# A change to a kernel

A Trainium2 kernel in Tile for eight cores. Each change is traced through the code before it is run; then its result is given, and at the end why.

## The inputs

From the reference program:

~~~python
kernel_name = 'mk_early_fusion_d1_tok_img512_r4_da2184'
~~~

The reference program's inputs, by name, type and shape, before any split over the cores:

~~~text
x: bfloat16 [16, 3, 224, 224]
txt: bfloat16 [16, 128, 128]
L0_tok_W: bfloat16 [128, 2352]
L0_tok_b: bfloat16 [128]
L0_tok_class_token: bfloat16 [1, 128]
L0_tok_pos_embed: bfloat16 [65, 128]
L0_attn_Wqk: bfloat16 [128, 256]
L0_attn_bqk: bfloat16 [256]
L0_attn_lepe_w: bfloat16 [128, 1, 3]
L0_attn_lepe_b: bfloat16 [128]
L0_ffn_gate_w: bfloat16 [8, 128]
L0_ffn_biases: bfloat16 [8]
L0_ffn_w1: bfloat16 [8, 128, 256]
L0_ffn_w3: bfloat16 [8, 128, 256]
L0_ffn_w2: bfloat16 [8, 256, 128]
L0_ffn_sw1: bfloat16 [128, 256]
L0_ffn_sw3: bfloat16 [128, 256]
L0_ffn_sw2: bfloat16 [256, 128]
~~~

## The kernel

This version passes the check below.

~~~python
import ml_dtypes
import numpy as np
from concourse import bass, mybir
from concourse.libnrt import PhysicalAddress, get_dma_mask_from_physical, physical_to_logical_core_id
BF = mybir.dt.bfloat16
F32 = mybir.dt.float32
ACT = mybir.ActivationFunctionType
ALU = mybir.AluOpType
ENG = mybir.EngineType
D = (0, 1, 0, 0, 2)
CH = ((0, 226), (226, 386))
TOK = (6, 7)
ORDER = (
    "G.8.1.0 G.5.0.1 G.0.1.2 G.6.1.3 TH..0. S.5.0. U.8.1.4 G.1.0.5 S.0.1. G.7.0.1 S.1.0. U.8.0.2 S.8.1. "
    "G.2.1.5 S.6.1. CT..0.0 H.8.1. S.7.0. L.0.0.3 CC..0. L.1.0.4 C.8.0. T.8.1. X.0.0. G.0.0.1 S.2.1. G.1.1.0 "
    "G.8.0.2 X.1.0. S.0.0. U.0.0.5 U.0.1.3 S.8.0. G.2.0.1 H.0.0. U.1.0.4 S.1.1. P.8.0. U.1.1.2 H.0.1. S.2.0. "
    "G.4.0.0 G.7.1.5 H.1.0. C.1.1. T.0.0. G.6.0.1 S.7.1. P.1.1. X.2.0. G.4.1.3 S.4.0. T.8.0. G.3.0.2 S.6.0. "
    "X.3.0. U.2.0.4 T.1.1. S.3.0. U.3.0.5 X.4.0. G.3.1.0 C.2.0. T.0.1. U.4.0.1 X.5.0. C.3.0. U.4.1.2 P.2.0. "
    "U.2.1.4 H.4.0. T.1.0. S.3.1. U.5.0.5 C.2.1. X.6.0. U.5.1.0 T.4.0. X.7.0. S.4.1. P.3.0. U.6.0.1 H.5.0. "
    "U.3.1.4 U.7.0.3 C.3.1. H.6.0. T.2.0. T.5.0. P.2.1. T.3.0. H.7.0. U.7.1.5 T.6.0. P.3.1. H.4.1. C.7.1. "
    "G.5.1.4 T.7.0. S.5.1. T.2.1. T.4.1. EA..0. P.7.1. U.6.1.1 T.3.1. H.5.1. TA..0.3 H.6.1. YA..0. T.5.1. "
    "T.7.1. EB..0. T.6.1. TB..0. YB..0."
)
N = 193
NP = 194
NT = 2 * N
def input_shard_spec():
    ax = ("core_a", "core_b", "hbm")
    return {"x": (ax, None, None, None), "txt": (ax, None, None)}
def _chip(arm):
    first = int(arm) % 128 // 8 * 8
    return range(first, first + 8)
def _root_of(arm):
    rank = arm.logical % 8
    zero = arm.logical - rank
    return rank, next(p for p in _chip(arm) if physical_to_logical_core_id(p, arm.node_id_4) == zero)
def _tables():
    inv = 1.0 / 10000.0 ** (np.arange(8) / 8.0)
    ang = np.outer(np.arange(N), inv)
    cos, sin = np.cos(ang), np.sin(ang)
    cp = np.arange(128)
    s, h, j = cp // 64, (cp // 8) % 8, cp % 8
    sgn = np.where(s == 0, -1.0, 1.0)[:, None]
    cosT, sinT = cos[:, j].T, sin[:, j].T * sgn
    mask = (h[:, None] == (cp // 16)[None, :]).astype(np.float64)
    jj = np.arange(64) % 8
    ctab = np.zeros((128, 6, 64))
    for z, rows in enumerate((slice(65, 193), slice(0, 65))):
        n = len(cos[rows])
        ctab[:n, 3 * z] = cos[rows][:, jj]
        ctab[:n, 3 * z + 1] = -sin[rows][:, jj]
        ctab[:n, 3 * z + 2] = sin[rows][:, jj]
    f = lambda cols: np.concatenate(cols, 1).astype(ml_dtypes.bfloat16)
    return f([ctab.reshape(128, 384)]), f([mask, cosT, sinT])
def kernel(tc, ins, outs):
    nc = tc.nc
    out = outs[0]
    groups = [list(range(8))]
    t1, t2 = _tables()
    t1_d = nc.inline_tensor(t1, name="t1")
    t2_d = nc.inline_tensor(t2, name="t2")
    with (
        tc.tile_pool(name="sb", bufs=1) as sp,
        tc.tile_pool(name="wk", bufs=3) as wp,
        tc.tile_pool(name="ps", bufs=6, space=bass.MemoryType.PSUM) as pp,
        tc.tile_pool(name="po", bufs=1, space=bass.MemoryType.PSUM) as po,
        tc.manual_schedule(engines={ENG.PE, ENG.Activation, ENG.DVE, ENG.Pool, ENG.SP}),
    ):
        def bank(shape, dt=F32, nm="bk"):
            return pp.tile(list(shape), dt, name=nm, tag="bk")
        def sb(shape, dt, nm):
            return sp.tile(list(shape), dt, name=nm)
        nc.scalar.preload_act_table_set("natural_log_exp_and_others")
        txt = sb([128, 256], BF, "txt")
        nc.sync.dma_start(out=txt[:], in_=ins["txt"].rearrange("b (p t) c -> (b p) (t c)", t=2))
        W = sb([128, 2352], BF, "W")
        nc.scalar.dma_start(out=W[:], in_=ins["L0_tok_W"][:, :])
        X = sb([84, 4160], BF, "X")
        Wqk = sb([128, 256], BF, "Wqk")
        def load_x(eng, b, c):
            eng.dma_start(
                out=X[c * 28:(c + 1) * 28, b * 2048:(b + 1) * 2048].rearrange("p (h w) -> p h w", w=256),
                in_=bass.AP(ins["x"], (b * 3 + c) * 50176 - 32 * b, [[224, 28], [6272, 8], [1, 256]]),
            )
        load_x(nc.sync, 0, 0)
        load_x(nc.scalar, 0, 1)
        load_x(nc.sync, 0, 2)
        nc.scalar.dma_start(out=Wqk[:], in_=ins["L0_attn_Wqk"][:, :])
        load_x(nc.sync, 1, 0)
        load_x(nc.sync, 1, 1)
        load_x(nc.sync, 1, 2)
        T1 = sb([128, 384], BF, "T1")
        nc.sync.dma_start(out=T1[:], in_=t1_d[:, :])
        T2 = sb([128, 514], BF, "T2")
        nc.sync.dma_start(out=T2[:], in_=t2_d[:, :])
        w1 = sb([128, 9, 256], BF, "w1")
        w3 = sb([128, 9, 256], BF, "w3")
        w2 = sb([128, 9, 2, 128], BF, "w2")
        nc.sync.dma_start(out=w1[:, 8], in_=ins["L0_ffn_sw1"][:, :])
        nc.sync.dma_start(out=w3[:, 8], in_=ins["L0_ffn_sw3"][:, :])
        nc.sync.dma_start(out=w2[:, 8], in_=ins["L0_ffn_sw2"].rearrange("(p t) d -> p t d", t=2))
        nc.sync.dma_start(out=w1[:, 0:8], in_=ins["L0_ffn_w1"][:].rearrange("e d h -> d e h"))
        nc.sync.dma_start(out=w3[:, 0:8], in_=ins["L0_ffn_w3"][:].rearrange("e d h -> d e h"))
        nc.sync.dma_start(out=w2[:, 0:8], in_=ins["L0_ffn_w2"][:].rearrange("e (p t) d -> p e t d", t=2))
        idf = sb([128, 128], F32, "idf")
        nc.gpsimd.memset(idf[:], 0.0)
        nc.gpsimd.affine_select(
            out=idf[:], in_=idf[:], pattern=[[-1, 128]], compare_op=ALU.not_equal, fill=1.0, base=0, channel_multiplier=1
        )
        onesm = sb([128, 128], BF, "onesm")
        nc.vector.memset(onesm[:], 1.0 / 128.0)
        zer = sb([128, 512], BF, "zer")
        nc.vector.memset(zer[:].bitcast(F32), 0.0)
        bqk = sb([2, 256], BF, "bqk")
        nc.vector.memset(bqk[:], 1.0)
        idb = sb([128, 128], BF, "idb")
        nc.vector.tensor_copy(idb[:], idf[:])
        cen = sb([128, 128], BF, "cen")
        nc.vector.tensor_tensor(cen[:], idb[:], onesm[:], ALU.subtract)
        swp = sb([128, 128], BF, "swp")
        nc.vector.tensor_copy(swp[:, 0:64], idb[:, 64:128])
        nc.vector.tensor_copy(swp[:, 64:128], idb[:, 0:64])
        ones = sb([128, 512], BF, "ones")
        nc.vector.memset(ones[:], 1.0)
        epsL = sb([128, 1], F32, "epsL")
        nc.vector.memset(epsL[:], 1e-5)
        epsD = sb([128, 1], F32, "epsD")
        nc.vector.memset(epsD[:], N * 1e-6)
        onef = sb([1, 1], F32, "onef")
        nc.vector.memset(onef[:], 1.0)
        neg1 = sb([128, 1], F32, "neg1")
        nc.vector.memset(neg1[:], -1.0)
        nc.gpsimd.dma_start(out=bqk[0:1], in_=ins["L0_attn_bqk"][:].unsqueeze(0))
        rows = sb([75, 128], BF, "rows")
        lbr = sb([1, 128], BF, "lbr")
        nc.gpsimd.dma_start(out=lbr[:], in_=ins["L0_attn_lepe_b"][:].unsqueeze(0))
        nc.gpsimd.dma_start(out=rows[65:66], in_=ins["L0_tok_b"][:].unsqueeze(0))
        nc.gpsimd.dma_start(out=rows[66:67], in_=ins["L0_tok_class_token"][:, :])
        nc.gpsimd.dma_start(out=rows[0:65], in_=ins["L0_tok_pos_embed"][:, :])
        nc.gpsimd.dma_start(out=rows[67:75], in_=ins["L0_ffn_gate_w"][:, :])
        lw = sb([128, 3], BF, "lw")
        nc.gpsimd.dma_start(out=lw[:], in_=ins["L0_attn_lepe_w"].rearrange("c o k -> c (o k)"))
        gb = sb([97, 8], BF, "gb")
        nc.gpsimd.dma_start(out=gb[:], in_=ins["L0_ffn_biases"][:].unsqueeze(0).broadcast_to([97, 8]))
        lwf = sb([128, 3], F32, "lwf")
        dg = sb([128, 3, 128], BF, "dg")
        mask, cosT, sinT = T2[:, 0:128], T2[:, 128:128 + N], T2[:, 321:321 + N]
        ctab = T1[:].rearrange("p (k f) -> p k f", k=6)
        A = lambda dt, nm: sb([128, 2, NP], dt, nm)
        hT, hTb, hc, sq, lnv, rstd = A(F32, "hT"), A(BF, "hTb"), A(F32, "hc"), A(BF, "sq"), A(F32, "lnv"), A(F32, "rstd")
        xlo, xn, xnb, qe, q, qc, qs = A(BF, "xlo"), A(F32, "xn"), A(BF, "xnb"), A(F32, "qe"), A(BF, "q"), A(BF, "qc"), A(BF, "qs")
        h2b, hc2, sq2 = A(BF, "h2b"), A(F32, "hc2"), A(BF, "sq2")
        ln2, rs2 = A(F32, "ln2"), A(F32, "rs2")
        lnd, rec, md0, att = sb([97, 4, 8], F32, "lnd"), sb([97, 4, 8], F32, "rec"), sb([128, 2, 8], BF, "md0"), sb([97, 2, 2, 128], BF, "att")
        for a in (q, qc, qs):
            nc.gpsimd.memset(a[:, :, N:NP], 1.0)
        x2, h2 = sb([128, 2, N], BF, "x2f"), sb([128, 2, N], F32, "h2f")
        recv = [sb([128, 8, 256], BF, f"recv{b}") for b in range(2)]
        yos = [po.tile([128, 512], F32, name=f"yo{b}") for b in range(2)]
        yof = yos[0][:]
        yts = [yos[i][:, 0:hi - lo] for i, (lo, hi) in enumerate(CH)]
        rows_ = [(hi - lo) // 2 for lo, hi in CH]
        yo1 = yos[0][:rows_[1], 0:256].rearrange("p (i d) -> p i d", i=2)
        kvp = yos[1][:, 0:256].rearrange("p (b d) -> p b d", b=2)
        Wq = sb([128, 128], BF, "Wq")
        bq = sb([2, 128], BF, "bq")
        Wk = Wqk[:, 128:256].rearrange("p (h s j) -> p s h j", s=2, j=8)
        bk = bqk[:, 128:256].rearrange("p (h s j) -> p s h j", s=2, j=8)
        def dummy(k, n=512):
            for _ in range(k):
                nc.tensor.matmul(yof[:, :n], lhsT=onesm[:], rhs=zer[:, :n], start=True, stop=True)
        def ln_a(lo, hi):
            n = hi - lo
            sl = slice(lo, hi)
            cm = bank([128, 2, 2, n], nm="cm")
            nc.tensor.matmul(cm[:, 0], lhsT=cen[:], rhs=hTb[:, :, sl], start=True, stop=True)
            nc.tensor.matmul(cm[:, 1], lhsT=onesm[:], rhs=hTb[:, :, sl], start=True, stop=True)
            nc.scalar.activation(sq[:, :, sl], cm[:, 0], ACT.Square)
            return cm[:, 1]
        def ln_b(lo, hi):
            sl = slice(lo, hi)
            vp = bank([128, 2, hi - lo], nm="vp")
            nc.tensor.matmul(vp[:], lhsT=onesm[:], rhs=sq[:, :, sl], start=True, stop=True)
            nc.scalar.activation(lnv[:, :, sl], vp[:], ACT.Ln, bias=epsL[:])
        def ln_c(lo, hi):
            sl = slice(lo, hi)
            nc.scalar.activation(rstd[:, :, sl], lnv[:, :, sl], ACT.Exp, scale=-0.5)
        def centre(lo, hi, src, mp):
            sl = slice(lo, hi)
            nc.vector.tensor_tensor(hc[:, :, sl], src[:, :, sl], mp, ALU.subtract)
        def biases(n):
            kp = bank([128, 2, 128], nm="kp")
            qp = bank([128, 2, n], nm="qp")
            for b in range(2):
                nc.tensor.matmul(kp[:n, b], lhsT=ones[0:2, :n], rhs=bk, start=b == 0, stop=False, skip_group_check=True)
            nc.tensor.matmul(qp[:], lhsT=bq[:], rhs=ones[0:2, 0:2 * n].rearrange("p (b n) -> p b n", b=2), start=True, stop=False, skip_group_check=True)
            return kp, qp
        def norm(lo, hi):
            sl = slice(lo, hi)
            nc.vector.tensor_tensor(xnb[:, :, sl], hc[:, :, sl], rstd[:, :, sl], ALU.mult)
            nc.gpsimd.tensor_tensor(xn[:, :, sl], hc[:, :, sl], rstd[:, :, sl], ALU.mult)
            nc.gpsimd.tensor_tensor(xlo[:, :, sl], xn[:, :, sl], xnb[:, :, sl], ALU.subtract)
        def attn_a(lo, hi, kp, qp):
            n = hi - lo
            sl = slice(lo, hi)
            for b in range(2):
                nc.tensor.matmul(kp[:n, b], lhsT=xnb[:, b, sl], rhs=Wk, start=False, stop=True, skip_group_check=True)
            nc.tensor.matmul(qp[:], lhsT=Wq[:], rhs=xnb[:, :, sl], start=False, stop=True, skip_group_check=True)
            vps = bank([128, 2, 128], BF, nm="vps")
            for b in range(2):
                nc.tensor.transpose(vps[:n, b], xnb[:, b, sl], idb[:])
            return vps
        def attn_b(lo, hi, kp, qp, vps, mid=lambda: None, late=lambda f: f()):
            n = hi - lo
            sl = slice(lo, hi)
            first = lo > 0
            ke = wp.tile([128, 2, 128], F32, name="ke")
            k = wp.tile([128, 2, 128], BF, name="k")
            v = wp.tile([128, 2, 128], BF, name="v")
            kc = wp.tile([128, 2, 128], BF, name="kc")
            ks = wp.tile([128, 2, 128], BF, name="ks")
            ti = 0 if first else 3
            nc.scalar.activation(ke[:n], kp[:n], ACT.Exp, bias=neg1[:n])
            mid()
            nc.scalar.activation(qe[:, :, sl], qp[:], ACT.Exp, bias=neg1[:])
            late(lambda: nc.scalar.copy(v[:n], vps[:n]))
            nc.vector.scalar_tensor_tensor(k[:n], ke[:n], 1.0, kp[:n], ALU.min, ALU.max)
            nc.gpsimd.tensor_tensor(
                ks[:n, :, 64:128], k[:n, :, 0:64], ctab[:n, ti + 2].unsqueeze(1).broadcast_to([n, 2, 64]), ALU.mult)
            return k, kc, ks, v
        def attn_b2(lo, hi, qp, k, kc, ks, v):
            n = hi - lo
            sl = slice(lo, hi)
            ti = 0 if lo > 0 else 3
            nc.vector.tensor_tensor(
                kc[:n].rearrange("p b (s f) -> p (b s) f", s=2), k[:n].rearrange("p b (s f) -> p (b s) f", s=2),
                ctab[:n, ti].unsqueeze(1).broadcast_to([n, 4, 64]), ALU.mult)
            nc.vector.tensor_tensor(
                ks[:n, :, 0:64], k[:n, :, 64:128], ctab[:n, ti + 1].unsqueeze(1).broadcast_to([n, 2, 64]), ALU.mult)
            if lo == 0:
                nc.vector.scalar_tensor_tensor(q[:, :, sl], qe[:, :, sl], 1.0, qp[:], ALU.min, ALU.max)
        def text_q(qp):
            nc.vector.scalar_tensor_tensor(q[:, :, 65:N], qe[:, :, 65:N], 1.0, qp[:], ALU.min, ALU.max)
        def attn_c(lo, hi, k, kc, ks, v):
            n = hi - lo
            sl = slice(lo, hi)
            first = lo > 0
            st = dict(skip_group_check=True)
            for b in range(2):
                nc.tensor.matmul(ksp[:, b:b + 1], lhsT=k[:n, b], rhs=ones[:n, 0:1], start=first and b == 0, stop=not first, **st)
            for b in range(2):
                nc.tensor.matmul(kvp[:, b], lhsT=kc[:n, b], rhs=v[:n, b], start=first and b == 0, stop=False, **st)
            for b in range(2):
                nc.tensor.matmul(kvp[:, b], lhsT=ks[:n, b], rhs=v[:n, b], start=False, stop=not first, **st)
        def rope_w(lo, hi):
            n = hi - lo
            sl = slice(lo, hi)
            qw = bank([128, 2, n], nm="qw")
            nc.tensor.matmul(qw[:], lhsT=swp[:], rhs=q[:, :, sl], start=True, stop=True)
            cT = cosT[:, sl].unsqueeze(1).broadcast_to([128, 2, n])
            sT = sinT[:, sl].unsqueeze(1).broadcast_to([128, 2, n])
            nc.gpsimd.tensor_tensor(qc[:, :, sl], q[:, :, sl], cT, ALU.mult)
            return qw, sT
        def rope_q(lo, hi, qw, sT):
            nc.vector.tensor_tensor(qs[:, :, lo:hi], qw[:], sT, ALU.mult)
        def tap(k, lo, hi):
            for part in (xnb, xlo):
                for b in B2:
                    nc.tensor.matmul(acc[b][:, lo:hi], lhsT=dg[:, k], rhs=part[:, b, lo + k - 1:hi + k - 1], start=False, stop=True, skip_group_check=True)
        Wf = W[:].bitcast(F32).rearrange("p (c j) -> p c j", j=14)
        Xv = X[:].rearrange("p (b r) -> p b r", b=2)[:, :, 0:2048].rearrange("p b (h w) -> p b h w", w=256)
        wts = []
        def w_turn(g):
            m = min(4, 14 - 4 * g)
            wps = bank([84, 4, 128], nm="wps")
            for t in range(m):
                nc.tensor.transpose(wps[:, t], Wf[:, :, 4 * g + t], idf[:])
            wt = sb([84, 4, 128], F32, f"wt{g}")
            wts.append((m, wt, wps))
        def w_evac(g, eng):
            m, wt, wps = wts[g]
            if eng == "v":
                nc.vector.tensor_copy(wt[:, :m], wps[:, :m])
            else:
                nc.scalar.copy(wt[:, :m], wps[:, :m])
        B2 = range(2)
        md = sb([128, 2, 128], BF, "md")
        maskb = mask.unsqueeze(1).broadcast_to([128, 2, 128])
        dummy(4)
        tp = bank([128, 2, 128], BF)
        for t in range(2):
            nc.tensor.transpose(tp[:, t], txt[:, 128 * t:128 * t + 128], idb[:])
        dummy(1)
        nc.vector.tensor_copy(hTb[:, :, 65:N].rearrange("c b (p t) -> c b p t", t=2), tp[:].rearrange("c t (b p) -> c b p t", b=2))
        perm = lambda o, i: nc.vector.tensor_copy(
            o.rearrange("p (s h j) -> p s h j", s=2, j=8), i.rearrange("p (h s j) -> p s h j", s=2, j=8))
        mp = ln_a(65, N)
        centre(65, N, hTb, mp)
        dummy(1)
        ln_b(65, N)
        perm(Wq[:], Wqk[:, 0:128])
        perm(bq[:], bqk[:, 0:128])
        for g in range(4):
            w_turn(g)
        w_evac(0, "s")
        ln_c(65, N)
        rp = bank([128, 75], BF, nm="rp")
        rT = sb([128, 75], F32, "rT")
        posT, bT, clsT, gT = rT[:, 0:65], rT[:, 65:66], rT[:, 66:67], rT[:, 67:75]
        pe = bank([128, 2, 8, 8], nm="pe")
        def patches(b, lo, hi):
            for j in range(lo, hi):
                wtb = wts[j // 8][1][:].bitcast(BF).rearrange("p a (h t) -> p a h t", t=2)
                rhs = Xv[:, b, :, j:j + 197:28]
                nc.tensor.matmul(pe[:, b], lhsT=wtb[:, j % 8 // 2, :, j % 2], rhs=rhs, start=j == 0 and b == 0, stop=j == 27, skip_group_check=True)
        w_evac(1, "v")
        w_evac(2, "s")
        patches(0, 0, 8)
        nc.tensor.transpose(rp[:], rows[:], idb[:75, :75])
        nc.scalar.copy(rT[:], rp[:])
        norm(65, N)
        w_evac(3, "v")
        nc.vector.tensor_copy(lwf[:], lw[:])
        for b in range(2):
            nc.gpsimd.tensor_tensor(hTb[:, b, 0:1], clsT, posT[:, 0:1], ALU.mult)
            nc.gpsimd.tensor_tensor(hT[:, b, 0:1], clsT, posT[:, 0:1], ALU.mult)
        for k in range(3):
            nc.vector.tensor_scalar(dg[:, k], idb[:], lwf[:, k:k + 1], None, ALU.mult)
        patches(1, 0, 8)
        for lo, hi in ((8, 16), (16, 28)):
            for b in range(2):
                patches(b, lo, hi)
        kp, qp = biases(128)
        vps = attn_a(65, N, kp, qp)
        pos = posT[:, 1:65].unsqueeze(1).broadcast_to([128, 2, 64])
        pev = pe[:].rearrange("p b h w -> p b (h w)")
        nc.vector.scalar_tensor_tensor(hTb[:, :, 1:65], pev, bT, pos, ALU.add, ALU.mult)
        nc.vector.scalar_tensor_tensor(hT[:, :, 1:65], pev, bT, pos, ALU.add, ALU.mult)
        hlo = sb([128, 2, 65], BF, "hlo")
        nc.gpsimd.tensor_tensor(hlo[:], hT[:, :, 0:65], hTb[:, :, 0:65], ALU.subtract)
        def turn():
            mp = ln_a(0, 65)
            centre(0, 65, hT, mp)
        after = []
        kk = attn_b(65, N, kp, qp, vps, turn, after.append)
        acc = [bank([128, N], nm=f"acc{b}") for b in B2]
        for b in B2:
            nc.tensor.matmul(acc[b][:, 65:N], lhsT=idb[:], rhs=hTb[:, b, 65:N], start=True, stop=True, skip_group_check=True)
        tap(0, 66, N)
        ln_b(0, 65)
        ln_c(0, 65)
        after[0]()
        tap(1, 65, N)
        qp_text = qp
        kp, qp = biases(65)
        ksp = bank([128, 2], nm="ksp")
        attn_b2(65, N, qp_text, *kk)
        norm(0, 65)
        text_q(qp_text)
        vps = attn_a(0, 65, kp, qp)
        attn_c(65, N, *kk)
        qwt, sTt = rope_w(65, N)
        tap(2, 65, N - 1)
        for b in B2:
            for part in (hTb[:, b, 0:65], hlo[:, b]):
                nc.tensor.matmul(acc[b][:, 0:65], lhsT=idb[:], rhs=part, start=False, stop=True, skip_group_check=True)
        for b in B2:
            nc.tensor.matmul(acc[b][:], lhsT=lbr[:], rhs=ones[0:1, 0:N], start=False, stop=True, skip_group_check=True)
        tap(1, 0, 65)
        tap(0, 1, 66)
        tap(2, 0, 65)
        kk = attn_b(0, 65, kp, qp, vps)
        attn_b2(0, 65, qp, *kk)
        attn_c(0, 65, *kk)
        qw, sT = rope_w(0, 65)
        dp = bank([97, 4, 8], nm="dp")
        nc.vector.tensor_tensor(md0[:], mask[:, ::16].unsqueeze(1).broadcast_to([128, 2, 8]), ksp[:].unsqueeze(2).broadcast_to([128, 2, 8]), ALU.mult)
        half = lambda u: slice(97 * u, 97 * u + 97)
        for i in range(4):
            nc.tensor.matmul(dp[:, i], lhsT=q[:, i // 2, half(i % 2)], rhs=md0[:, i // 2], start=i == 0, stop=True, skip_group_check=True)
        nc.scalar.activation(lnd[:], dp[:], ACT.Ln, bias=epsD[:97])
        nc.scalar.activation(rec[:], lnd[:], ACT.Exp, scale=-1.0)
        rope_q(65, N, qwt, sTt)
        nc.vector.tensor_tensor(md[:], kvp, maskb, ALU.mult)
        rope_q(0, 65, qw, sT)
        nm = [bank([97, 2, 128], nm=f"nm{b}") for b in B2]
        for u in (1, 0):
            for b in B2:
                nc.tensor.matmul(nm[b][:, u], lhsT=qc[:, b, half(u)], rhs=md[:, b], start=u == 1, stop=False, skip_group_check=True)
                nc.tensor.matmul(nm[b][:, u], lhsT=qs[:, b, half(u)], rhs=md[:, b], start=False, stop=True, skip_group_check=True)
        dummy(2)
        nc.gpsimd.memset(h2b[:, :, N:NP], 0.0)
        xf = A(F32, "xf")
        nc.gpsimd.memset(xf[:, :, N:NP], 0.0)
        for b in B2:
            nc.gpsimd.memset(recv[b][:].bitcast(F32), 0.0)
        cm2, vp2 = [], []
        for b in B2:
            nc.vector.tensor_tensor(
                att[:, b].rearrange("p u (h e) -> p (u h) e", h=8), nm[b][:].rearrange("p u (h e) -> p (u h) e", h=8),
                rec[:, 2 * b:2 * b + 2].rearrange("p u h -> p (u h)").unsqueeze(2).broadcast_to([97, 16, 16]), ALU.mult)
        for b in B2:
            for u in B2:
                m = 97 - u
                nc.tensor.matmul(acc[b][:, 97 * u:97 * u + m], lhsT=att[:m, b, u], rhs=idb[:m, :m], start=False, stop=True, skip_group_check=True)
            nc.scalar.copy(h2b[:, b, 0:N], acc[b][:])
            cm2.append(bank([128, 256], nm=f"cm2{b}"))
            nc.tensor.matmul(cm2[b][:, :NP], lhsT=cen[:], rhs=h2b[:, b], start=True, stop=True)
            nc.scalar.activation(sq2[:, b], cm2[b][:, :NP], ACT.Square)
        mean2 = bank([128, 2, 256], nm="mean2")
        nc.tensor.matmul(mean2[:, :, :NP], lhsT=onesm[:], rhs=h2b[:], start=True, stop=True)
        vp2 = [bank([128, 256], nm=f"vp2{b}") for b in B2]
        for b in B2:
            nc.vector.tensor_copy(h2[:, b], acc[b][:])
        for b in B2:
            nc.tensor.matmul(vp2[b][:, :NP], lhsT=onesm[:], rhs=sq2[:, b], start=True, stop=True)
            nc.vector.tensor_tensor(hc2[:, b, 0:N], h2[:, b], mean2[:, b, :N], ALU.subtract)
        for b in B2:
            nc.scalar.activation(ln2[:, b], vp2[b][:, :NP], ACT.Ln, bias=epsL[:])
        for b in B2:
            nc.scalar.activation(rs2[:, b], ln2[:, b], ACT.Exp, scale=-0.5)
        dummy(D[4])
        for b in B2:
            nc.vector.tensor_tensor(xf[:, b, 0:N], hc2[:, b, 0:N], rs2[:, b, 0:N], ALU.mult)
        nc.gpsimd.tensor_tensor(x2[:, 0], hc2[:, 0, 0:N], rs2[:, 0, 0:N], ALU.mult)
        nc.vector.tensor_tensor(x2[:, 1], hc2[:, 1, 0:N], rs2[:, 1, 0:N], ALU.mult)
        nc.scalar.preload_act_table_set("silu_and_others")
        sm = lambda shape, nm: sb(shape, F32, nm)
        y = sb([128, 2, 256], BF, "y")
        x2f = x2[:].rearrange("p b n -> p (b n)")
        h2f = h2[:].rearrange("p b n -> p (b n)")
        sb_, mx, mb = (sm([97, 4, 8], nm) for nm in ("sb_", "mx", "mb"))
        g1, g2, th, u_ = sm([97, 4, 8], "g1"), sm([97, 4, 8], "g2"), sm([97, 4, 2], "th"), sm([97, 4, 2], "u_")
        du, su, ru = (sm([97, 4], nm) for nm in ("du", "su", "ru"))
        comb = sb([97, 4, 8], BF, "comb")
        scls = [bank([97, 2, 8], nm="scl") for _ in B2]
        def logits(b, u):
            nc.tensor.matmul(scls[b][:, u], lhsT=xf[:, b, 97 * u:97 * u + 97], rhs=gT, start=u == 0, stop=True, skip_group_check=True)
        def ranks(b):
            for u in B2:
                nc.vector.max(mx[:, 2 * b + u], scls[b][:, u])
            nc.vector.tensor_tensor(sb_[:, 2 * b:2 * b + 2], scls[b][:], gb[:].unsqueeze(1).broadcast_to([97, 2, 8]), ALU.add)
            for u in B2:
                nc.vector.max(mb[:, 2 * b + u], sb_[:, 2 * b + u])
        def weigh():
            b8 = lambda a: a.broadcast_to([97, 4, 8])
            nc.gpsimd.tensor_tensor(du[:], th[:, :, 0], th[:, :, 1], ALU.subtract)
            nc.vector.tensor_tensor(g1[:], sb_[:], b8(mb[:, :, 0:1]), ALU.is_ge)
            nc.gpsimd.tensor_tensor(g1[:], g1[:], b8(du[:].unsqueeze(2)), ALU.mult)
            nc.vector.tensor_scalar(u_[:], th[:], 1.0, 1e-30, ALU.add, ALU.max)
            nc.vector.tensor_tensor(g2[:], sb_[:], b8(mb[:, :, 1:2]), ALU.is_ge)
            nc.vector.tensor_tensor(su[:], u_[:, :, 0], u_[:, :, 1], ALU.add)
            nc.vector.tensor_tensor(g2[:], g2[:], b8(u_[:, :, 1:2]), ALU.mult)
            nc.vector.reciprocal(ru[:], su[:])
            nc.vector.tensor_tensor(g1[:], g1[:], g2[:], ALU.add)
            nc.vector.tensor_tensor(comb[:], g1[:], b8(ru[:].unsqueeze(2)), ALU.mult)
        xes = sb([128, 8, NT], BF, "xes")
        cT_ = sb([8, NT], BF, "cT_")
        cbc = sb([128, 8, NT], BF, "cbc")
        ysb = [sb([128, hi - lo], BF, f"ysb{c}") for c, (lo, hi) in enumerate(CH)]
        banks = [bank([128, 512], nm="mb") for _ in range(6)]
        at, sl, hid, done, toks = {}, {}, {}, [0, 0], 0
        im = lambda a: a.rearrange("p (b u) n -> p b (u n)", b=2)[:, :, 0:N]
        pair = lambda ap, c: ap[:, 0:2 * (CH[c][1] - CH[c][0])].rearrange("p (t n) -> p t n", t=2)
        four = lambda ap: ap[:, 0:388].rearrange("p (i n) -> p i n", i=4)
        def moe(op, e, c, k):
            nonlocal toks
            lo, hi = CH[c]
            if k is not None:
                at[op, e, c] = banks[k]
            if op in "GU":
                w, rhs = (w1, x2f[:, lo:hi]) if op == "G" else (w3, x2f[:, lo:hi] if e == 8 else xes[:, e, lo:hi])
                for t in range(2):
                    nc.tensor.matmul(pair(at[op, e, c], c)[:, t], lhsT=w[:, e, t::2], rhs=rhs, start=t == 0, stop=t == 1, skip_group_check=True)
            elif op == "S":
                sl[e, c] = sb([128, 2, hi - lo], BF, f"sl{e}_{c}")
                nc.scalar.activation(sl[e, c][:], pair(at["G", e, c], c), ACT.Silu)
            elif op == "H":
                hid[e, c] = wp.tile([128, 2, 256], BF, name="hid", bufs=8)[:, :, :hi - lo]
                nc.vector.tensor_tensor(hid[e, c], pair(at["U", e, c], c), sl[e, c][:], ALU.mult)
            elif op == "C":
                hid[e, c] = wp.tile([128, 2, 256], BF, name="bs", bufs=8)[:, :, :hi - lo]
                nc.scalar.copy(hid[e, c], pair(at["U", e, c], c))
            elif op == "P":
                nc.gpsimd.tensor_tensor(hid[e, c], hid[e, c], sl[e, c][:], ALU.mult)
            elif op == "T":
                tok = c == 1 and e in TOK
                if not tok:
                    done[c] += 1
                for t in range(2):
                    if not tok:
                        nc.tensor.matmul(yts[c], lhsT=w2[:, e, t], rhs=hid[e, c][:, t], start=done[c] == 1 and t == 0, stop=t == 1, skip_group_check=True)
                        continue
                    for i in range(2):
                        nc.tensor.matmul(yo1[:, i], lhsT=hid[e, c][:, t, i::2], rhs=w2[:, e, t], start=toks == 0, stop=t == 1, skip_group_check=True)
                        toks += 1
            elif op == "L":
                for i in range(4):
                    nc.tensor.matmul(four(at[op, e, c])[:, i], lhsT=comb[:, i, e:e + 1].broadcast_to([97, 128]), rhs=idb[:97, :97], start=i == 0, stop=True, skip_group_check=True)
            elif op == "X" and e < 2:
                nc.vector.tensor_tensor(xes[:, e].rearrange("p (b n) -> p b n", b=2), x2[:], im(four(at["L", e, c])), ALU.mult)
            elif op == "X":
                nc.vector.tensor_tensor(xes[:, e], x2f, cbc[:, e], ALU.mult)
            elif op == "TH":
                nc.scalar.activation(th[:], mx[:, :, 0:2], ACT.Tanh, scale=0.5)
                weigh()
            elif op == "CT":
                for i in range(4):
                    nc.tensor.matmul(four(at[op, e, c])[:8, i], lhsT=comb[:, i], rhs=idb[:97, :97], start=i == 0, stop=True, skip_group_check=True)
            elif op == "CC":
                nc.vector.tensor_copy(cT_[:].rearrange("p (b n) -> p b n", b=2), im(four(at["CT", e, c])[:8]))
                for x in range(2, 8):
                    nc.sync.dma_start(out=cbc[:, x], in_=cT_[x:x + 1].unsqueeze(1).broadcast_to([1, 128, NT]))
            elif op in ("EA", "EB"):
                c = "AB".index(op[1])
                nc.vector.tensor_tensor(ysb[c][:], yts[c], h2f[:, slice(*CH[c])], ALU.add)
            elif op == "TA":
                for i in range(2):
                    nc.tensor.matmul(at[op, e, c][:rows_[0], 128 * i:128 * i + 128], lhsT=ysb[0][:, i::2], rhs=idb[:], start=i == 0, stop=True, skip_group_check=True)
            elif op == "YA":
                nc.scalar.copy(y[:rows_[0], 0], at["TA", e, c][:rows_[0], 0:256])
                send(0)
            elif op == "TB":
                for i in range(2):
                    nc.tensor.matmul(yo1[:, i], lhsT=ysb[1][:, i::2], rhs=idb[:], start=toks == 0, stop=True, skip_group_check=True)
                    toks += 1
            elif op == "YB":
                nc.vector.tensor_copy(y[:rows_[1], 1, 0:128], yo1[:, 0])
                nc.scalar.copy(y[:rows_[1], 1, 128:256], yo1[:, 1])
                send(1)
            else:
                assert False, op
        with tc.collective(replica_groups=groups, shared_outs=[recv[0][:], recv[1][:]], sems=2) as cc:
            def send(b):
                for arm in tc.SwitchCoreId([ENG.Pool]):
                    rank, root = _root_of(arm)
                    if rank == 0:
                        tot = sum(bin(get_dma_mask_from_physical(p_, root)).count("1") for p_ in _chip(arm) if p_ != root)
                        if b == 0:
                            cc.wait_entry_barrier(synchronizes=[])
                        cc.wait_inc(cc.sems[b], tot, acquire=[recv[b][:]])
                    else:
                        pa = PhysicalAddress.from_phys(root, node_id=arm.node_id_4)
                        cc.remote_dma(
                            recv[b][:rows_[b], rank], y[:rows_[b], b], remote_sem=cc.sems[b], pid=pa.pnc, routing_id=pa.rid,
                            dma_engine_mask=get_dma_mask_from_physical(int(arm) % 128, root),
                        )
            steps = [step.split(".") for step in ORDER.split()]
            for b, u in ((0, 0), (0, 1), (1, 0)):
                logits(b, u)
            ranks(0)
            for i, (op, e, c, k) in enumerate(steps):
                if i == 1:
                    logits(1, 1)
                    ranks(1)
                moe(op, int(e) if e else 0, int(c), int(k) if k else None)
        o = out[:].rearrange("(r b) n d -> r (b n) d", b=2)
        for arm in tc.SwitchCoreId([ENG.SP]):
            if arm.logical % 8 == 0:
                for b in B2:
                    tok2 = o[:, slice(*CH[b])].rearrange("r (p t) d -> p r (t d)", t=2)
                    nc.sync.dma_start(out=tok2[:, 0], in_=y[:rows_[b], b])
                    nc.sync.dma_start(out=tok2[:, 1:8], in_=recv[b][:rows_[b], 1:8])
~~~

## The check

Each version is built for the chip and then run in the instruction-level simulator with its race detector on. The run must end, and the outputs must be finite and agree with the reference within bounds. A version can fail by a data race, a semaphore race, a deadlock, NaN or inf, wrong values, a read of memory that it has not written, or a refusal by the build. The simulator fills memory that was never written with NaN and refuses most reads of bytes that still belong to an earlier tile. Tile gives a tile its slot at its first write; tiles of one tag take their slots in the order in which the code first writes them, while other ready work may be reordered; a deadlock over slots is found when the kernel is built.

## Change 1, to the kernel above

~~~diff
--- before.py
+++ after.py
@@ -189,11 +189,12 @@
             sl = slice(lo, hi)
             nc.vector.tensor_tensor(hc[:, :, sl], src[:, :, sl], mp, ALU.subtract)
         def biases(n):
-            kp = bank([128, 2, 128], nm="kp")
-            qp = bank([128, 2, n], nm="qp")
+            kq = bank([128, 512], nm="kq")
+            kp = kq[:, 0:256].rearrange("p (b c) -> p b c", b=2)
+            qp = kq[:, 256:256 + 2 * n].rearrange("p (b n) -> p b n", b=2)
             for b in range(2):
                 nc.tensor.matmul(kp[:n, b], lhsT=ones[0:2, :n], rhs=bk, start=b == 0, stop=False, skip_group_check=True)
-            nc.tensor.matmul(qp[:], lhsT=bq[:], rhs=ones[0:2, 0:2 * n].rearrange("p (b n) -> p b n", b=2), start=True, stop=False, skip_group_check=True)
+            nc.tensor.matmul(qp[:], lhsT=bq[:], rhs=ones[0:2, 0:2 * n].rearrange("p (b n) -> p b n", b=2), start=False, stop=False, skip_group_check=True)
             return kp, qp
         def norm(lo, hi):
             sl = slice(lo, hi)
@@ -350,7 +351,9 @@
         ln_b(0, 65)
         ln_c(0, 65)
         after[0]()
+        dummy(1)
         tap(1, 65, N)
+        dummy(1, 256)
         qp_text = qp
         kp, qp = biases(65)
         ksp = bank([128, 2], nm="ksp")
~~~

### Trace

1. Hunks. (a) `biases`: two tag-"bk" tiles become one, `kq = bank([128, 512])`, 2048 bytes, one full bank; `kp` is columns 0–255, `qp` is columns 256 to 256+2n; the `qp` bias matmul goes from `start=True` to `start=False`. (b) One `dummy(1)` before and one `dummy(1, 256)` after `tap(1, 65, N)`, writing `yos[0]`. No semaphore or collective line changes.

2. Are the views legal? For n=128, `qp` covers 256–511 and ends at the bank edge; for n=65 it covers 256–385. `kp[:n, b]` and `qp[:]` index access patterns with the old shapes. `scalar_tensor_tensor(k[:n], ke[:n], 1.0, kp[:n], ...)` still has one PSUM tensor; `ke` is in SBUF. This holds.

3. Do the dummies harm live data? `yof` is `yos[0]`; its real users, `yts[0]` and `yo1`, start in the later `moe` steps, and `kvp` is in `yos[1]`. The operands `onesm` and `zer` are set early. No reader meets these writes.

4. Can slots run out? With six slots, live tiles at the second `biases` are the first `kq` (until `text_q(qp_text)`), `acc[0]` and `acc[1]`. The second `kq` and `ksp` make five, and `vps` makes six. The old code had separate `kp` and `qp` here, hence one more. No new slot wait forms a cycle.

5. Can ACT reading `qp` meet DVE reading `kp` in one bank? `nc.scalar.activation(qe[:, :, sl], qp[:], ...)` and the `k` instruction now touch one bank, which the Trainium skill calls a collision when unordered. Both views belong to the single tile `kq`, and same-bank accesses of two engines within one tile are serialized. The cost is time only.

6. Written bits, first call, n=128. `kp[:128, 0]` with `start=b == 0` clears the whole bank over four quadrants. `kp[:, 1]` then overwrites, and `qp[:]` without start finds clear bits in 256–511 and overwrites on all 128 partitions. The additions in `attn_a` follow on set bits. This call is sound.

7. Second call, n=65. The only start is on `kp[:65, 0]`. The Trainium skill's PSUM page gives the cleared region as the bank times the quadrants the matmul writes: ⌈65/32⌉ = 3, so partitions 0–95. `qp[:]` has `lhsT=bq[:]`, 128 columns, so it writes partitions 0–127. Quadrant 3 is cleared by no matmul of this tile. Formerly `start=True` on `qp` cleared it.

8. What is left in quadrant 3, columns 256–385? That depends on the slot's last owner. First writes run: tp, cm, vp, four wps, pe, rp, `kq`, vps, cm (65), acc0, acc1, vp (65), `kq`. Taking the oldest released slot each time: tp–wps2 take s0–s5, wps3 s0, pe s1, rp s2, first `kq` s3, vps s4, cm (65) s5, acc0 s2, acc1 s0, vp (65) s1, and the second `kq` s5.

9. State of s5: cm (65) is `[128, 2, 2, 65]`. Its second matmul, `start=True`, clears the bank, then sets columns 130–259 on all quadrants. Columns 256–259 therefore keep set bits in quadrant 3. The `qp` bias matmul adds there onto the earlier tile's means: partitions 96–127, batch 0, tokens 0–3. That accumulation reads bytes still belonging to an earlier tile.

10. Would another slot save it? If the last owner is vps, its 2-byte transposes clear the bits and set none; vp (65) leaves only columns 0–129 set. Either lets `qp` overwrite correctly. So the fault depends on the allocator's choice among free slots, which the printed lines do not fix.

11. Does anything later mask it? `attn_a` adds to `qp` with `start=False`, then `qe` and `q` read all 128 partitions, and `dp`, `qc` and `qw` use them. No line rewrites those columns.

12. Weighing: shapes, slots, engine order and dummies close. The one fault is the missing clear of partitions 96–127 in the 65-token call. If the slot carries set bits, the first symptom is an accumulation reading an earlier tile's bytes; if that read were let through, the symptom would be slightly wrong queries for four tokens. Under oldest-free allocation the bits are set. The forecast is a refused stale read, with a pass possible under a lucky slot.

Verdict before the run: it reads memory that it has not written, or goes out of bounds (chance of passing: 36 in 100).

### Result

The version read memory that it had not written, or went out of bounds.

~~~text
concourse.bass_interp.WorkerFailure: Worker process crashed during simulation: 1 (exit code 1), 2 (exit code 1), 3 (exit code 1), 4 (exit code 1), 5 (exit code 1), 6 (exit code 1), 7 (exit code 1), 8 (exit code 1)
Worker 1 raised RuntimeError: Attempt to read data for psum tensor kq_377 (id: 18) accessed memory that's potentially conflicting with
- cm_350 (line 70, id: 14)
(The other workers' errors are in this exception's `raised`, and on stderr.)
~~~

## Trying a fix

Steps 7 to 9 found this: `kq_377` is the 65-token tile, `cm_350` the earlier owner of its bytes. The first matmul there must clear all four quadrants; only the one on `qp[:]`, with 128 columns in `bq`, can, so it goes first with `start=True`, and `kp` follows without start.

~~~diff
--- before.py
+++ after.py
@@ -193,7 +193,7 @@
             kp = kq[:, 0:256].rearrange("p (b c) -> p b c", b=2)
             qp = kq[:, 256:256 + 2 * n].rearrange("p (b n) -> p b n", b=2)
-            for b in range(2):
-                nc.tensor.matmul(kp[:n, b], lhsT=ones[0:2, :n], rhs=bk, start=b == 0, stop=False, skip_group_check=True)
-            nc.tensor.matmul(qp[:], lhsT=bq[:], rhs=ones[0:2, 0:2 * n].rearrange("p (b n) -> p b n", b=2), start=False, stop=False, skip_group_check=True)
+            nc.tensor.matmul(qp[:], lhsT=bq[:], rhs=ones[0:2, 0:2 * n].rearrange("p (b n) -> p b n", b=2), start=True, stop=False, skip_group_check=True)
+            for b in range(2):
+                nc.tensor.matmul(kp[:n, b], lhsT=ones[0:2, :n], rhs=bk, start=False, stop=False, skip_group_check=True)
             return kp, qp
         def norm(lo, hi):
~~~

The `qp` matmul writes 128 partitions, so its start clears the bank in every quadrant, whichever slot `kq` gets. Both `kp` halves then find clear bits in columns 0 to 255 and overwrite; all additions in `attn_a` follow on set bits. The tile count and the order of first writes stay as they were in a version that was built. The remaining risk is a race or slot fault that the crash hid, which the shared tile makes unlikely. Chance of passing: 93 in 100.

The patched version passed the check.

The run confirms that the two groups can share one bank when the matmul on `qp` clears it first; the patched version was not run on a chip. The patch cures the fault and gives up nothing of the change: the merged tile and both dummies stay. No run tested the dummies alone. Widening the first `kp` matmul to 128 columns of `ones`, into `kp[:, 0]`, would also clear all four quadrants.

## Why change 1 failed

The deciding rule comes from the Trainium skill's page on PSUM: a start clears the written bits of its bank only in the 32-partition quadrants that its output touches. Before the change `qp` had its own tile and its own `start=True` over 128 partitions. A chip would be harmed too, given that slot: stale means would be added to four tokens' queries in 32 channels. The size of that error was not run.

The trace in hindsight. Steps 7 to 9 decided it, and recounting gives the same quadrants and columns. Step 8 rested on a guess, "Taking the oldest released slot each time"; the message settles that a `cm` tile was in conflict, and the id gap of four fits the 65-token one: `acc0`, `acc1`, `vp` and `kq` follow it in code order. Step 10's doubt about another slot is thereby closed for this build. Step 12's "slightly wrong queries" was not run. The patched version passed, so no second fault that the check reports lay behind the first.

To carry over. When two accumulation groups are merged into one PSUM bank under a single start flag, check that the starting matmul's output covers every 32-partition quadrant that the other group writes, for each size the helper is called with.
